# Semaphores of the chunked logit hand-off (liftT to lift_row to lift) shared by the Activation and SP queues

A Trainium2 kernel in raw Bass, reviewed for correctness before it was run.

## The reference

~~~python
import numpy as np
import jax
import jax.numpy as jnp
def _softmax(x, axis=-1):
    return jax.nn.softmax(x, axis=axis)
def _gelu(x):
    return jax.nn.gelu(x, approximate=True)
def _silu(x):
    return jax.nn.silu(x)
def _sigmoid(x):
    return jax.nn.sigmoid(x)
def _layernorm(x, axis=-1, eps=1e-05):
    m = jnp.mean(x, axis=axis, keepdims=True)
    v = jnp.var(x, axis=axis, keepdims=True)
    return (x - m) / jnp.sqrt(v + eps)
def _scatter_add(tgt, idx, src, axis=0):
    return tgt.at[idx].add(src)
def _segment_sum(src, seg, n):
    return jax.ops.segment_sum(src, seg, n)
kernel_name = 'mk_gnn_preln_d2_gnn_r32_e559c8'
def setup_inputs(seed: int=0):
    np.random.seed(seed)
    _w = jnp.asarray
    def _rec_inputs():
        import jax
        import jax.numpy as jnp
        _gk = jax.random.key(seed)
        x = -0.0003929 + 0.9999 * jax.random.normal(jax.random.fold_in(_gk, 1), (512, 1024), jnp.float32)
        src = jax.random.randint(jax.random.fold_in(_gk, 2), (8192,), 0, 512, jnp.int32)
        dst = jax.random.randint(jax.random.fold_in(_gk, 3), (8192,), 0, 512, jnp.int32)
        _o = jnp.argsort(dst, stable=True)
        src = src[_o]
        dst = dst[_o]
        edge_weight = jax.random.uniform(jax.random.fold_in(_gk, 12), (8192,), jnp.float32, 0.0, 0.999994)
        return (x, src, dst, edge_weight)
    x, src, dst, edge_weight = _rec_inputs()
    def _L0_gnn_setup():
        import jax, jax.numpy as jnp
        import numpy as np
        NH, NO = (128, 384)
        N = NH + NO
        E_HH, E_OO, E_HO = (256, 1280, 512)
        E = E_HH + E_OO + E_HO
        D = 1024
        key = jax.random.key(seed)
        ks = jax.random.split(key, 12)
        w = lambda k, s: jax.random.normal(k, s, jnp.float32) * 0.02
        return {'n_f': jax.random.normal(ks[0], (N, D), jnp.float32), 'W_hh': w(ks[1], (2 * D, D)), 'b_hh': jnp.zeros((D,), jnp.float32), 'W_oo': w(ks[2], (2 * D, D)), 'b_oo': jnp.zeros((D,), jnp.float32), 'W_ho': w(ks[3], (2 * D, D)), 'b_ho': jnp.zeros((D,), jnp.float32), 'W_a': w(ks[4], (D, 1)), 'b_a': jnp.zeros((1,), jnp.float32), 'W_hn': w(ks[5], (2 * D, D)), 'b_hn': jnp.zeros((D,), jnp.float32), 'W_on': w(ks[6], (2 * D, D)), 'b_on': jnp.zeros((D,), jnp.float32), 'edge_src': jax.random.randint(ks[7], (E,), 0, N, jnp.int32), 'edge_dst': jax.random.randint(ks[8], (E,), 0, N, jnp.int32)}
    _L0_gnn_all = _L0_gnn_setup()
    _L0_gnn_in = {k: v for k, v in _L0_gnn_all.items() if k in ('W_hh', 'b_hh', 'W_oo', 'b_oo', 'W_ho', 'b_ho', 'W_a', 'b_a', 'W_hn', 'b_hn', 'W_on', 'b_on')}
    del _L0_gnn_all
    def _L1_gnn_setup():
        import jax, jax.numpy as jnp
        import numpy as np
        N_NODES = 512
        N_EDGES = 4096
        D = 1024
        key = jax.random.key(seed)
        k_x, k_w, k_W, k_s, k_d = jax.random.split(key, 5)
        x = jax.random.normal(k_x, (N_NODES, D), dtype=jnp.float32)
        edge_w = jax.random.uniform(k_w, (N_EDGES,), dtype=jnp.float32)
        W = jax.random.normal(k_W, (D, D), dtype=jnp.float32) * (1.0 / np.sqrt(D))
        b = jnp.zeros((D,), dtype=jnp.float32)
        src = jax.random.randint(k_s, (N_EDGES,), 0, N_NODES)
        dst = jax.random.randint(k_d, (N_EDGES,), 0, N_NODES)
        return {'x': x, 'edge_w': edge_w, 'W': W, 'b': b, 'src': src, 'dst': dst}
    _L1_gnn_all = _L1_gnn_setup()
    _L1_gnn_in = {k: v for k, v in _L1_gnn_all.items() if k in ('W', 'b')}
    del _L1_gnn_all
    return {'x': x, 'src': src, 'dst': dst, 'edge_weight': edge_weight, 'L0_gnn_W_hh': _L0_gnn_in['W_hh'], 'L0_gnn_b_hh': _L0_gnn_in['b_hh'], 'L0_gnn_W_oo': _L0_gnn_in['W_oo'], 'L0_gnn_b_oo': _L0_gnn_in['b_oo'], 'L0_gnn_W_ho': _L0_gnn_in['W_ho'], 'L0_gnn_b_ho': _L0_gnn_in['b_ho'], 'L0_gnn_W_a': _L0_gnn_in['W_a'], 'L0_gnn_b_a': _L0_gnn_in['b_a'], 'L0_gnn_W_hn': _L0_gnn_in['W_hn'], 'L0_gnn_b_hn': _L0_gnn_in['b_hn'], 'L0_gnn_W_on': _L0_gnn_in['W_on'], 'L0_gnn_b_on': _L0_gnn_in['b_on'], 'L1_gnn_W': _L1_gnn_in['W'], 'L1_gnn_b': _L1_gnn_in['b']}
def reference(x, src, dst, edge_weight, L0_gnn_W_hh, L0_gnn_b_hh, L0_gnn_W_oo, L0_gnn_b_oo, L0_gnn_W_ho, L0_gnn_b_ho, L0_gnn_W_a, L0_gnn_b_a, L0_gnn_W_hn, L0_gnn_b_hn, L0_gnn_W_on, L0_gnn_b_on, L1_gnn_W, L1_gnn_b):
    import jax
    import jax.numpy as jnp
    def _L0_gnn_ref(n_f, W_hh, b_hh, W_oo, b_oo, W_ho, b_ho, W_a, b_a, W_hn, b_hn, W_on, b_on, edge_src, edge_dst):
        import jax, jax.numpy as jnp
        import numpy as np
        NH, NO = (128, 384)
        N = NH + NO
        E_HH, E_OO, E_HO = (256, 1280, 512)
        E = E_HH + E_OO + E_HO
        D = 1024
        feat = jnp.concatenate([n_f[edge_src], n_f[edge_dst]], axis=1)
        e_hh = jax.nn.relu(feat[:E_HH] @ W_hh + b_hh)
        e_oo = jax.nn.relu(feat[E_HH:E_HH + E_OO] @ W_oo + b_oo)
        e_ho = jax.nn.relu(feat[E_HH + E_OO:] @ W_ho + b_ho)
        e_f = jnp.concatenate([e_hh, e_oo, e_ho], axis=0)
        logit = (e_f @ W_a + b_a)[:, 0]
        m = jax.lax.stop_gradient(jax.ops.segment_max(logit, edge_dst, num_segments=N))
        ex = jnp.exp(logit - m[edge_dst])
        den = jax.ops.segment_sum(ex, edge_dst, num_segments=N)
        alpha = ex / den[edge_dst]
        z_f = jax.ops.segment_sum(alpha[:, None] * n_f[edge_src], edge_dst, num_segments=N)
        nf2 = jnp.concatenate([n_f, z_f], axis=1)
        h_new = jax.nn.relu(nf2[:NH] @ W_hn + b_hn)
        o_new = jax.nn.relu(nf2[NH:] @ W_on + b_on)
        return jnp.concatenate([h_new, o_new], axis=0)
    def _L1_gnn_ref(x, edge_w, W, b, src, dst):
        import jax, jax.numpy as jnp
        import numpy as np
        N_NODES = 512
        N_EDGES = 4096
        D = 1024
        n = x.shape[0]
        ones = jnp.ones_like(edge_w)
        w_out = jax.ops.segment_sum(edge_w, src, num_segments=n)
        w_in = jax.ops.segment_sum(edge_w, dst, num_segments=n)
        c = edge_w * jax.lax.rsqrt(w_out[src] * w_in[dst])
        deg_out = jnp.clip(jax.ops.segment_sum(ones, src, num_segments=n), 1.0)
        deg_in = jnp.clip(jax.ops.segment_sum(ones, dst, num_segments=n), 1.0)
        xs = x * jax.lax.rsqrt(deg_out)[:, None]
        msg = xs[src] * c[:, None]
        agg = jax.ops.segment_sum(msg, dst, num_segments=n)
        agg = agg * jax.lax.rsqrt(deg_in)[:, None]
        return jax.nn.relu(agg @ W + b)
    h = jnp.maximum(_layernorm(x, axis=-1), 0.0)
    x = x + _L0_gnn_ref(h, L0_gnn_W_hh, L0_gnn_b_hh, L0_gnn_W_oo, L0_gnn_b_oo, L0_gnn_W_ho, L0_gnn_b_ho, L0_gnn_W_a, L0_gnn_b_a, L0_gnn_W_hn, L0_gnn_b_hn, L0_gnn_W_on, L0_gnn_b_on, src, dst)
    h = jnp.maximum(_layernorm(x, axis=-1), 0.0)
    x = x + _L1_gnn_ref(h, edge_weight, L1_gnn_W, L1_gnn_b, src, dst)
    return x
_drawn_inputs = setup_inputs
def setup_inputs(seed=0):
    import zlib
    import numpy as np
    out = dict(_drawn_inputs(seed))
    spreads = {'L0_gnn_b_hh': (0.0, 2.0),
     'L0_gnn_b_oo': (0.0, 2.0),
     'L0_gnn_b_ho': (0.0, 0.8),
     'L0_gnn_b_hn': (0.0, 0.1),
     'L0_gnn_b_on': (0.0, 0.1),
     'L1_gnn_b': (0.0, 0.1)}
    factors = {'edge_weight': 38.599,
     'L0_gnn_W_hh': 8.0,
     'L0_gnn_W_oo': 8.0,
     'L0_gnn_W_ho': 6.522,
     'L0_gnn_W_a': 6.174,
     'L1_gnn_W': 3.171}
    for name, (base, spread) in spreads.items():
        noise = np.random.default_rng([zlib.crc32(name.encode()), seed]).standard_normal(out[name].shape)
        drawn = base * np.exp(spread * noise) if base else spread * noise
        out[name] = jnp.asarray(drawn.astype(out[name].dtype))
    for name, factor in factors.items():
        out[name] = (out[name] * factor).astype(out[name].dtype)
    return out
~~~

## The kernel before

This version failed with a semaphore race:

~~~text
SemaphoreRace: SP (I-352) increments semaphore 164:lift_out from 448 to 464 and is not ordered after Activation (I-1438)'s wait for it >= 448, which can be met by Activation (I-1432) (incremented it to 400), Activation (I-1433) (incremented it to 416), Activation (I-1434) (incremented it to 432), Activation (I-1435) (incremented it to 448) and also by Activation (I-1433) (incremented it to 416), Activation (I-1434) (incremented it to 432), Activation (I-1435) (incremented it to 448) and this update: on hardware the wait may pass after either.
~~~

Parts that the change does not touch are left out, as marked.

~~~python
from contextlib import ExitStack
import concourse.bass as bass
from concourse import mybir
from concourse.alu_op_type import AluOpType as ALU
ACT = mybir.ActivationFunctionType
AX = mybir.AxisListType
F32, F32R, BF16, F16 = mybir.dt.float32, mybir.dt.float32r, mybir.dt.bfloat16, mybir.dt.float16
F8, U8, I32 = mybir.dt.float8e4, mybir.dt.uint8, mybir.dt.int32
P = 128
EPS = 1e-5
TINY = 1e-30
BIG = float(2 ** 20)
MARK = 64.0
MARK_F8 = 2.0
TILE_HH, TILE_OO = 2, 12
BLOCK_H = 1
def tile_order(T):
    first = 16
    runs = [(0, first, T - first)]
    runs.append((T - first, TILE_OO, first - TILE_OO))
    runs.append((T - TILE_OO, TILE_HH, TILE_OO - TILE_HH))
    runs.append((T - TILE_HH, 0, TILE_HH))
    return runs
class Step:
    def __init__(self, eng, sem):
        self.eng, self.sem, self.n = eng, sem, 0
    def __call__(self, ins):
        self.n += 1
        ins.then_inc(self.sem, 1)
        self.eng.wait_ge(self.sem, self.n)
def build(nc, x, src, dst, edge_w, W_hh, b_hh, W_oo, b_oo, W_ho, b_ho, W_a, b_a, W_hn, b_hn, W_on, b_on,
          W_1, b_1, out):
    N, D = x.shape
    E = src.shape[0]
    B, K, T = N // P, D // P, E // P
    H = D // 2
    CT = 8
    NC = T // CT
    CE = CT * P
    RUNS = tile_order(T)
    TE = T - TILE_HH
    kind_of = lambda i: 0 if i < T - TILE_OO else 1
    kinds = [(W_ho, b_ho), (W_oo, b_oo)]
    UNITS = 2 * len(kinds)
    C_TOP = K * UNITS
    C_HH = C_TOP + 2 * K
    C_BOT = C_HH + 2 * K
    C_L1 = C_BOT + 2 * K
    C_END = C_L1 + K
    RAW = range(C_TOP, C_BOT)
    def split_no(c):
        return c if c < C_TOP else c - len(RAW)
    def chunk_of(n):
        return n if n < C_TOP else n + len(RAW)
    def chunk_rows(c):
        if c < C_TOP:
            u, k = c // K, c % K
            w, row = kinds[u // 2][0], (u % 2) * D + k * P
        elif C_HH <= c < C_BOT:
            w, row = W_hh, (c - C_HH) * P
        elif c < C_L1:
            bottom = c >= C_BOT
            q, k = (c - (C_BOT if bottom else C_TOP)) // K, c % K
            w, row = (W_hn if bool(q) != bottom else W_on), bottom * D + k * P
        else:
            w, row = W_1, (c - C_L1) * P
        return w[row:row + P, :]
    with ExitStack() as ctx:
        place = [(nc.sbuf_base + 31) // 32 * 32]
        size = {F32: 4, F32R: 4, I32: 4, BF16: 2, F16: 2, U8: 1}
        def sb(name, shape, dt, over=None):
            n = size[dt]
            for d in shape[1:]:
                n *= d
            at = place[0] if over is None else over
            t = nc.alloc_sbuf_tensor_at(name, shape, dt, offset=at)
            if over is None:
                place[0] += (n + 31) // 32 * 32
                assert place[0] <= nc.sbuf_usable_end, (name, place[0])
            return t, at
        def sem(name):
            return ctx.enter_context(nc.semaphore(name))
        banks = ctx.enter_context(nc.psum_tensor("banks", [P, 8 * H], F32))
        bank = [banks[:, i * H:(i + 1) * H] for i in range(8)]
        xf, at = sb("xf", [P, B, D], F32)
        STAGE = 8
        stage, _ = sb("stage", [P, STAGE, H], F32, over=at)
        fT_hi, at = sb("fT_hi", [P, K, N], F32R)
        fT_raw, _ = sb("fT_raw", [P, K, N], F32, over=at)
        fT_lo, _ = sb("fT_lo", [P, K, N], F32R)
        SLOTS = 4
        w_raw, at = sb("w_raw", [P, SLOTS, D], F32)
        out_stage, _ = sb("out_stage", [P, 8, H], F32, over=at)
        w_hi, at = sb("w_hi", [P, 4, D], F32R)
        w_lo, _ = sb("w_lo", [P, 4, D], F32R)
        RING = 4
        pair_size = 2 * (3 + 1) * N * 2
        pick_dst = [sb(f"pick_dst{r}", [P, 2, 3, N], BF16, over=at + r * pair_size)[0] for r in range(RING)]
        pick_src = [sb(f"pick_src{r}", [P, 2, N], BF16, over=at + r * pair_size + 2 * 3 * N * 2)[0]
                    for r in range(RING)]
        member, at = sb("member", [P, B, E], U8)
        hn_hi, _ = sb("hn_hi", [P, B, D], F32R, over=at)
        hn_lo, _ = sb("hn_lo", [P, B, D], F32R, over=at + B * D * 4)
        hf, _ = sb("hf", [P, B, D], F32, over=at + 2 * B * D * 4)
        adjwT, _ = sb("adjwT", [P, B, N], F32, over=at + 3 * B * D * 4)
        ROWS, REPS = 5, 6
        rows, at = sb("rows", [P, ROWS, 2, D], F32)
        dst_rep, _ = sb("dst_rep", [P, REPS, CE], I32, over=at)
        eye, _ = sb("eye", [P, B, N], BF16, over=at + REPS * CE * 4)
        adjT_hi, _ = sb("adjT_hi", [P, B, N], F32R, over=at + ROWS * 2 * D * 4 - 2 * B * N * 4)
        adjT_lo, _ = sb("adjT_lo", [P, B, N], F32R, over=at + ROWS * 2 * D * 4 - B * N * 4)
        h_edge, at = sb("h_edge", [P, 2, TILE_HH, D], F32)
        adj, _ = sb("adj", [P, B, N], F32, over=at)
        wa_rep, _ = sb("wa_rep", [P, D], F32)
        bias, at = sb("bias", [P, 2, D], F32)
        masked, _ = sb("masked", [P, CE], U8)
        lift, at = sb("lift", [P, CE], F32)
        tally, _ = sb("tally", [P, E // 2], U8, over=at)
        ids_row, _ = sb("ids_row", [T, 2, P], I32, over=at)
        ids_rowf, _ = sb("ids_rowf", [T, 3, P], F32, over=at + 2 * P * 4)
        e_part, at_e = sb("e_part", [P, 3, T], F32)
        pair_row, _ = sb("pair_row", [1, 3, T // 2], F32, over=at_e)
        nibble, _ = sb("nibble", [1, T // 8, 4], F32, over=at_e + 3 * T // 2 * 4)
        ident, _ = sb("ident", [P, P], F32)
        node_no, _ = sb("node_no", [P, N], F16)
        zeros, _ = sb("zeros", [P, P], BF16)
        ids_f, _ = sb("ids_f", [P, 3, T], F32)
        ids_i, _ = sb("ids_i", [P, 2, T], I32)
        node_id, _ = sb("node_id", [P, B], F32)
        w_part, _ = sb("w_part", [P, 3, T], F32, over=at_e)
        pair_end, _ = sb("pair_end", [P, T], BF16)
        tile_lo, _ = sb("tile_lo", [T, 2], F32)
        pair_word, _ = sb("pair_word", [1, T // 8], I32)
        w_col, at = sb("w_col", [P, T, 4], BF16)
        part16, _ = sb("part16", [P, T], BF16)
        rest, _ = sb("rest", [P, T], F32, over=at)
        at_w = at
        logit, at = sb("logit", [P, T], F32)
        ex, _ = sb("ex", [P, T], F32, over=at)
        lb, _ = sb("lb", [P, T], F32)
        lifted, _ = sb("lifted", [P, 2, 32], F32)
        liftT, _ = sb("liftT", [P, 2, 32], F32)
        me, _ = sb("me", [P, T], F32, over=at_w + T * 4)
        ba_rep, _ = sb("ba_rep", [P, 1], F32)
        ones_f, _ = sb("ones_f", [P, 1], F32)
        nhalf, _ = sb("nhalf", [P, B], F32)
        stats, _ = sb("stats", [P, B, 2, 6], F32)
        mv, _ = sb("mv", [P, B, 2], F32)
        veps, _ = sb("veps", [P, B], F32)
        rstd, _ = sb("rstd", [P, B], F32)
        count, _ = sb("count", [P, B, 2], F32)
        cmax, _ = sb("cmax", [P, B, NC], F32)
        deg_in, _ = sb("deg_in", [P, B], F32)
        deg_out, _ = sb("deg_out", [P, B], F32)
        wsum, _ = sb("wsum", [P, B], F32)
        w_out, _ = sb("w_out", [P, B], F32)
        f_dst, _ = sb("f_dst", [P, B], F32)
        f_src, _ = sb("f_src", [P, B], F32)
        rden, _ = sb("rden", [P, B], F32)
        mx, _ = sb("mx", [P, B], F32)
        mrest, _ = sb("mrest", [P, B], F32)
        mpart, _ = sb("mpart", [P, B, 3], BF16)
        table = [[nc.dram_tensor(f"table{k}{s}", [N, D], F32, kind="Internal").ap() for s in range(2)]
                 for k in range(3)]
        eye_row = nc.dram_tensor("eye_row", [N, N], BF16, kind="Internal").ap()
        h_row = nc.dram_tensor("h_row", [N, D], F32, kind="Internal").ap()
        lift_row = nc.dram_tensor("lift_row", [NC, CT, P], F32, kind="Internal").ap()
        h_out = sem("h_out"); hh_in = [[sem(f"hh_in{side}{r}") for r in range(TILE_HH)] for side in range(2)]; hhT_ready = sem("hhT_ready"); hh_raw_done = sem("hh_raw_done"); fT_raw_done = sem("fT_raw_done"); hh_logits = sem("hh_logits"); h_back = sem("h_back")
        words_ready = sem("words_ready"); x_in = [sem(f"x_in{b}") for b in range(B)]
        ids_in = sem("ids_in"); wa_in = sem("wa_in")
        dst_in = [sem(f"dst_in{s}") for s in range(REPS)]
        bias_in = [sem(f"bias_in{s}") for s in range(2)]
        w_in = [sem(f"w_in{s}") for s in range(SLOTS)]
        stored = [sem(f"stored{s}") for s in range(STAGE)]
        row_in = [sem(f"row_in{s}") for s in range(ROWS)]
        hi_done = sem("hi_done"); lo_done = sem("lo_done"); chunk_used = sem("chunk_used")
        bank_done = sem("bank_done"); evac = sem("evac")
        consts = sem("consts"); own = sem("dve_step"); consts2 = sem("pool_consts_own")
        idsf_ready = sem("idsf_ready"); idsT_ready = sem("idsT_ready"); ids_ready = sem("ids_ready")
        var_ready = sem("var_ready"); rstd_ready = sem("rstd_ready")
        h_pre = sem("h_pre"); h_ready = sem("h_ready"); hT_ready = sem("hT_ready")
        fT_hi_done = sem("fT_hi_done"); fT_lo_done = sem("fT_lo_done")
        member_done = sem("member_done"); count_done = sem("count_done"); edge_done = sem("edge_done")
        lift_ready = sem("lift_ready"); lift_out = sem("lift_out"); lift_in = sem("lift_in"); max_done = sem("max_done")
        pair_ready = sem("pair_ready"); odd_ready = sem("odd_ready"); eye_made = sem("eye_made"); eye_out = sem("eye_out"); src_in = [sem(f"src_in{r}") for r in range(RING)]; own_act = sem("act_step"); adj_done = sem("adj_done"); adj_full = sem("adj_full")
        adj_ready = sem("adj_ready"); adjT_done = sem("adjT_done"); adjwT_ready = sem("adjwT_ready")
        wsum_ready = sem("wsum_ready"); wdeg_ready = sem("wdeg_ready"); fac_ready = sem("fac_ready")
        mpart_ready = sem("mpart_ready"); me_done = sem("me_done"); arg_ready = sem("arg_ready"); ex_ready = sem("ex_ready")
        adjT_hi_done = sem("adjT_hi_done"); adjT_lo_done = sem("adjT_lo_done")
        hn_hi_done = sem("hn_hi_done"); hn_lo_done = sem("hn_lo_done")
        z_done = sem("z_done"); x_again = sem("x_again")
        x2_step = sem("x2_step"); t_ready = sem("t_ready"); out_ready = sem("out_ready")
        out_stored = sem("out_stored")
        TOP, HH, BOT, L1 = UNITS, UNITS + 1, UNITS + 2, UNITS + 3
        first_chunk = {TOP: C_TOP, HH: C_HH, BOT: C_BOT, L1: C_L1}
        done_before = {TOP: 7 * UNITS, HH: 7 * UNITS + 6, BOT: 7 * UNITS + 9, L1: 7 * UNITS + 15}
        def bank_ready(eng, unit, j):
            first, before = first_chunk.get(unit, K * unit), done_before.get(unit, 7 * unit)
            if unit == BOT:
                if j in (1, 7):
                    eng.wait_ge(chunk_used, first + (K if j == 1 else 2 * K))
                else:
                    eng.wait_ge(bank_done, before + max(j, 1))
            elif unit == TOP:
                if j in (1, 7):
                    eng.wait_ge(chunk_used, first + (2 * K if j == 1 else K))
                else:
                    eng.wait_ge(bank_done, before + (j - 1 if j > 1 else 6))
            elif j == (3 if unit == HH else 7):
                eng.wait_ge(chunk_used, first + (2 * K if unit == HH else K))
            else:
                eng.wait_ge(bank_done, before + j + 1)
        EDGES_BY = [0] * C_BOT
        for c in range(20, C_BOT):
            if c < 28:
                n = 2 * (c - 19)
            elif c < 32:
                n = 16 + c - 27
            elif c < 36:
                n = 20 + 2 * (c - 31)
            elif c < 44:
                n = 28 + 13 * (c - 35) // 8
            elif c < 52:
                n = 41 + 5 * (c - 43) // 8
            else:
                n = 46 + 16 * (c - 51) // 12
            EDGES_BY[c] = n
        LIFT_AFTER = (24, 28, 33, 38, 43, 53, 59)
        SEND_AFTER = (25, 29, 34, 39, 44, 54, 60)
        FETCH_AFTER = (26, 30, 35, 40, 45, 55, 61)
        MAX_AFTER = (27, 32, 37, 42, 47, 57)
        LAST_MAX = 8
        SP_LIFT = 7
        def send_lift(eng, c):
            eng.wait_ge(lift_ready, c + 1)
            for a in range(0, P, 32):
                eng.dma_start(lift_row[c, :, a:a + 32], liftT[a:a + CT, c % 2, :]).then_inc(lift_out, 16)
        def fetch_lift(eng, c):
            eng.wait_ge(lift_out, 16 * 4 * (c + 1))
            eng.wait_ge(count_done, 2 * B)
            if c >= 1:
                eng.wait_ge(max_done, B * c)
            eng.dma_start(lift[:, :], lift_row[c].rearrange("t p -> (t p)").partition_broadcast(P)).then_inc(lift_in, 16)
        block = ctx.enter_context(nc.Block())
        AB = ((0, 0), (0, 1), (1, 0))
        fT, wS, hn, adjT = (fT_hi, fT_lo), (w_hi, w_lo), (hn_hi, hn_lo), (adjT_hi, adjT_lo)
        @block.sync
        def _(sp):
            for b in range(B):
                sp.dma_start(xf[:, b, :], x[b * P:(b + 1) * P, :]).then_inc(x_in[b], 16)
            for a, arr in enumerate((src, dst, edge_w)):
                tgt = ids_row[:, a, :] if a < 2 else ids_rowf[:, a, :]
                for i0, t0, n in RUNS:
                    sp.dma_start(tgt[i0:i0 + n], arr[t0 * P:(t0 + n) * P].rearrange("(t p) -> t p", p=P)).then_inc(ids_in, 16)
            def load(c):
                if c - SLOTS in RAW:
                    sp.wait_ge(chunk_used, c - SLOTS + 1)
                elif c >= SLOTS:
                    sp.wait_ge(lo_done, split_no(c - SLOTS) + 1)
                sp.dma_start(w_raw[:, c % SLOTS, :], chunk_rows(c)).then_inc(w_in[c % SLOTS], 16)
            def load_bias(n, vec):
                sp.dma_start(bias[:, n % 2, :], vec.partition_broadcast(P)).then_inc(bias_in[n % 2], 16)
            LEAD = 7
            for c in range(SLOTS):
                load(c)
            sp.dma_start(wa_rep[:, :], W_a.rearrange("d o -> (d o)").partition_broadcast(P)).then_inc(wa_in, 16)
            sp.dma_start(ba_rep[:, :], b_a.partition_broadcast(P)).then_inc(wa_in, 16)
            load_bias(0, b_ho)
            load_bias(1, b_oo)
            sp.wait_ge(h_ready, B)
            sp.dma_start(h_row.rearrange("(b p) d -> p b d", p=P), xf[:, :, :]).then_inc(h_out, 16)
            for c in range(SLOTS, K + LEAD):
                load(c)
            for u in range(UNITS):
                for j in range(8):
                    e = 8 * u + j
                    sp.wait_ge(evac, e + 1)
                    m, n = j // 2, j % 2
                    sp.dma_start(table[u // 2][u % 2][m * P:(m + 1) * P, n * H:(n + 1) * H],
                                 stage[:, e % STAGE, :]).then_inc(stored[e % STAGE], 16)
                if u % 2 == 1:
                    load_bias(2 + u // 2, (b_hn, b_on)[u // 2])
                for c in range(K * (u + 1) + LEAD, K * (u + 2) + LEAD):
                    if c < C_TOP + SLOTS:
                        load(c)
            for c in range(C_TOP + SLOTS, C_HH + SLOTS):
                load(c)
            sp.wait_ge(evac, 8 * UNITS + 8)
            load_bias(4, b_hh)
            for c in range(C_HH + SLOTS, C_BOT + SLOTS):
                load(c)
            for c in range(SP_LIFT, NC):
                send_lift(sp, c)
                fetch_lift(sp, c)
            sp.wait_ge(me_done, 1)
            load_bias(5, b_1)
            sp.dma_start(hf[:, :, :], h_row.rearrange("(b p) d -> p b d", p=P)).then_inc(h_back, 16)
            sp.wait_ge(hn_lo_done, B)
            for c in range(C_BOT + SLOTS, C_BOT + K):
                load(c)
            for b in range(B):
                sp.dma_start(hf[:, b, :], x[b * P:(b + 1) * P, :]).then_inc(x_again, 16)
            for c in range(C_BOT + K, C_END):
                load(c)
            for j in range(8):
                m, n = j // 2, j % 2
                sp.wait_ge(out_ready, j + 1)
                sp.dma_start(out[m * P:(m + 1) * P, n * H:(n + 1) * H], out_stage[:, j, :]).then_inc(out_stored, 16)
            sp.wait_ge(out_stored, 16 * 8)
        @block.gpsimd
        def _(pool):
            pool.memset(ident[:, :], 0.0).then_inc(consts2, 1)
            pool.iota(node_no[:, :], [[1, N]], base=0, channel_multiplier=0,
                      allow_small_or_imprecise_dtypes=True).then_inc(consts, 1)
            pool.iota(node_id[:, :], [[P, B]], base=0, channel_multiplier=1,
                      allow_small_or_imprecise_dtypes=True).then_inc(consts, 1)
            pool.memset(ones_f[:, :], 1.0).then_inc(consts, 1)
            pool.memset(zeros[:, :], 0.0).then_inc(consts, 1)
            pool.memset(nhalf[:, :], -0.5).then_inc(consts, 1)
            pool.wait_ge(consts2, 1)
            pool.affine_select(out=ident[:, :], in_=ident[:, :], compare_op=ALU.not_equal, fill=1.0, base=0,
                               pattern=[[-1, P]], channel_multiplier=1).then_inc(consts, 1)
            pool.wait_ge(consts, 6)
            def power(n, dst_t, src_t, ready, done):
                pool.wait_ge(ready, n)
                pool.tensor_tensor(dst_t[:, :], src_t[:, :], nhalf[:, :], ALU.pow).then_inc(done, 1)
            power(1, rstd, veps, var_ready, rstd_ready)
            pool.wait_ge(ids_ready, 1)
            def fetch(i):
                kind, slot = kind_of(i), i % ROWS
                if i >= ROWS:
                    pool.wait_ge(edge_done, i - ROWS + 1)
                for side in range(2):
                    pool.indirect_dma_start(out=rows[:, slot, side, :], out_offset=None, in_=table[kind][side],
                                            in_offset=bass.IndirectOffsetOnAxis(ap=ids_i[:, side, i:i + 1], axis=0)
                                            ).then_inc(row_in[slot], 16)
            def tables_stored(kind):
                for s in range(STAGE):
                    pool.wait_ge(stored[s], 16 * 2 * (kind + 1))
            pool.wait_ge(h_out, 16)
            for side in range(2):
                for r in range(TILE_HH):
                    i = TE + r
                    pool.indirect_dma_start(out=h_edge[:, side, r, :], out_offset=None, in_=h_row,
                                            in_offset=bass.IndirectOffsetOnAxis(ap=ids_i[:, side, i:i + 1], axis=0)
                                            ).then_inc(hh_in[side][r], 16)
            def fetch_one_hot(pair, first_pair):
                slot = pair % RING
                if first_pair + pair >= RING:
                    pool.wait_ge(adj_done, first_pair + pair - (RING - 1))
                pool.indirect_dma_start(out=pick_src[slot][:, 0, :], out_offset=None, in_=eye_row,
                                        in_offset=bass.IndirectOffsetOnAxis(ap=ids_i[:, 0, 2 * pair:2 * pair + 1], axis=0)
                                        ).then_inc(src_in[slot], 16)
            tables_stored(0)
            pool.wait_ge(eye_out, 16)
            for i in range(TE):
                if i and kind_of(i) != kind_of(i - 1):
                    tables_stored(kind_of(i))
                fetch(i)
            pool.wait_ge(hh_logits, TILE_HH)
            for pair in range(T // 2):
                fetch_one_hot(pair, 0)
            power(1, f_dst, wsum, wsum_ready, fac_ready)
            power(1, f_src, w_out, wdeg_ready, fac_ready)
            for pair in range(T // 2):
                fetch_one_hot(pair, T // 2)
            for n in range(B):
                power(2 + n, rstd, veps, var_ready, rstd_ready)
        @block.scalar
        def _(act):
            def dst_rep_load(c):
                i0 = c * CT
                for p0, t0, n in RUNS:
                    a, z = max(i0, p0), min(i0 + CT, p0 + n)
                    if a < z:
                        t = t0 + a - p0
                        act.dma_start(dst_rep[:, c % REPS, (a - i0) * P:(z - i0) * P],
                                      dst[t * P:(t + z - a) * P].partition_broadcast(P)).then_inc(dst_in[c % REPS], 16)
            def hi(c):
                n = split_no(c)
                act.wait_ge(w_in[c % SLOTS], 16 * (c // SLOTS + 1))
                if n >= 4:
                    act.wait_ge(chunk_used, chunk_of(n - 4) + 1)
                act.activation(w_hi[:, n % 4, :], w_raw[:, c % SLOTS, :], ACT.Copy).then_inc(hi_done, 1)
            hi(0)
            for b in range(B):
                act.wait_ge(h_pre, b + 1)
                act.activation(xf[:, b, :], xf[:, b, :], ACT.Relu).then_inc(h_ready, 1)
            hi(1)
            for f in range(K):
                act.wait_ge(hT_ready, f + 1)
                act.activation(fT_hi[:, f, :], bank[f][:, :], ACT.Copy).then_inc(fT_hi_done, 1)
            hi(2)
            for c in range(REPS):
                dst_rep_load(c)
            hi(3)
            def evacuate(u):
                if u == 0:
                    act.wait_ge(h_out, 16)
                for j in range(8):
                    e = 8 * u + j
                    bank_ready(act, u, j)
                    if e >= STAGE:
                        act.wait_ge(stored[e % STAGE], 16 * (e // STAGE))
                    act.activation(stage[:, e % STAGE, :], bank[j][:, :], ACT.Copy).then_inc(evac, 1)
            def count_nodes(half, b):
                act.wait_ge(member_done, (half + 1) * NC // 2)
                if half or b:
                    act.wait_ge(count_done, half * B + b)
                act.activation(tally[:, :], member[:, b, half * (E // 2):(half + 1) * (E // 2)], ACT.Copy,
                               accum_out=count[:, b, half:half + 1]).then_inc(count_done, 1)
            def keep_edges(side):
                for g in range(K // 2):
                    act.wait_ge(hhT_ready, side * (K // 2) + g + 1)
                    act.activation(fT_raw[:, 2 * g:2 * g + 2, side * 2 * P:(side + 1) * 2 * P],
                                   bank[4 + g].rearrange("p (f e) -> p f e", f=2), ACT.Copy).then_inc(hh_raw_done, 1)
            sends = {after: c for c, after in enumerate(SEND_AFTER)}
            fetches = {after: c for c, after in enumerate(FETCH_AFTER)}
            for c in range(4, C_BOT):
                if c == C_HH + 4:
                    act.wait_ge(chunk_used, C_HH)
                    keep_edges(0)
                if c == C_HH + 8:
                    keep_edges(1)
                if c not in RAW:
                    hi(c)
                if c == 5:
                    act.wait_ge(eye_made, 1)
                    act.dma_start(eye_row.rearrange("(b p) n -> p b n", p=P), eye[:, :, :]).then_inc(eye_out, 16)
                if c == 11:
                    for r in range(REPS, NC):
                        act.wait_ge(member_done, r - REPS + 1)
                        dst_rep_load(r)
                if c in (11, 27):
                    evacuate((c - 11) // K)
                if c in (15, 16, 17, 18):
                    count_nodes(0, c - 15)
                if c in (20, 21, 22, 23):
                    count_nodes(1, c - 20)
# ... lines 440 to 460 left out
            EARLY = 3
# ... lines 462 to 468 left out
            for pair in range(EARLY, T // 2):
                pick(pair, (1,), T // 2)
                if pair % CT == CT - 1:
                    act.wait_ge(h_back, 16)
                    b = pair // CT
                    act.activation(hn_hi[:, b, :], hf[:, b, :], ACT.Copy).then_inc(hn_hi_done, 1)
            for s in range(B):
# ... lines 476 to 498 left out
        def _(dve):
# ... lines 500 to 507 left out
            def dst_loads(c):
                total = 0
                for cc in range(c % REPS, c + 1, REPS):
                    for p0, t0, n in RUNS:
                        total += max(cc * CT, p0) < min(cc * CT + CT, p0 + n)
                return total
            def norm_stats(blocks, arrived=None):
# ... lines 515 to 577 left out
            def lift_chunk(c):
                a, z = c * CT, (c + 1) * CT
                dve.wait_ge(edge_done, min(z, TE))
                if c == NC - 1:
                    dve.wait_ge(hh_logits, TILE_HH)
                step(dve.tensor_scalar(lb[:, a:z], logit[:, a:z], ba_rep[:, 0:1], None, ALU.add))
                step(dve.tensor_scalar(lifted[:, c % 2, 0:CT], lb[:, a:z], BIG, None, ALU.add))
                if c >= 2:
                    dve.wait_ge(lift_out, 16 * 4 * (c - 1))
                dve.transpose(liftT[:, c % 2, :], lifted[:, c % 2, :]).then_inc(lift_ready, 1)
            def chunk_max(c):
                dve.wait_ge(lift_in, 16 * (c + 1))
                for b in range(B):
                    if c or b:
                        dve.wait_ge(max_done, B * c + b)
                    dve.tensor_tensor_reduce(masked[:, :], lift[:, :], member[:, b, c * CE:(c + 1) * CE], 1.0 / MARK, 0.0,
                                             ALU.mult, ALU.max, cmax[:, b, c:c + 1]).then_inc(max_done, 1)
            def evacuate(u):
                kind = u // 2
# ... lines 597 to 615 left out
            def keep_top(banks):
                for j in banks:
                    m, n = j // 2, j % 2
                    bank_ready(dve, TOP, j)
                    dve.tensor_tensor(xf[:, m, n * H:(n + 1) * H], bank[j][:, :],
                                      bias[:, 0 if m < BLOCK_H else 1, n * H:(n + 1) * H], ALU.add).then_inc(evac, 1)
            lifts = {after: c for c, after in enumerate(LIFT_AFTER)}
            maxes = {after: c for c, after in enumerate(MAX_AFTER)}
# ... lines 624 to 676 left out
            words = [dve.value_load(pair_word[0:1, q:q + 1], min_val=0, max_val=16 ** 4 - 1) for q in range(T // 8)]
            lift_chunk(NC - 1)
            chunk_max(NC - 2)
            for pair in range(T // 2):
                spread(words[pair // 4], pair, w_part, 0)
                if pair == LAST_MAX:
                    chunk_max(NC - 1)
            dve.wait_ge(max_done, B * NC)
            step(dve.tensor_reduce(mx[:, :], cmax[:, :, :], AX.X, ALU.max))
            left = mx
            for k in range(3):
                ins = dve.tensor_copy(mpart[:, :, k], left[:, :])
                if k == 2:
                    ins.then_inc(mpart_ready, 1)
                else:
                    step(ins)
                    step(dve.tensor_tensor(mrest[:, :], left[:, :], mpart[:, :, k], ALU.subtract))
# ... lines 694 to 792 left out
        def _(pe):
# ... lines 794 to 826 left out
            ALL = range(8)
# ... lines 828 to 848 left out
            def transpose_edges(side):
                for r in range(TILE_HH):
                    pe.wait_ge(hh_in[side][r], 16)
                for g in range(K // 2):
                    if side == 0:
                        pe.wait_ge(evac, 8 * UNITS + g + 3)
                    else:
                        pe.wait_ge(hh_raw_done, g + 1)
                    for i in range(2):
# ... lines 858 to 936 left out
            def features(order, n_adj, n_hn, first_layer):
                for i, s in enumerate(order):
                    pe.wait_ge(adjT_lo_done, n_adj + (s + 1 if i == 0 or n_adj == 0 else B))
                    pe.wait_ge(hn_lo_done, n_hn + i + 1)
                    for f in range(K):
# ... lines 942 to 976 left out
_INS = ["x", "src", "dst", "edge_weight", "L0_gnn_W_hh", "L0_gnn_b_hh", "L0_gnn_W_oo", "L0_gnn_b_oo", "L0_gnn_W_ho",
        "L0_gnn_b_ho", "L0_gnn_W_a", "L0_gnn_b_a", "L0_gnn_W_hn", "L0_gnn_b_hn", "L0_gnn_W_on", "L0_gnn_b_on",
        "L1_gnn_W", "L1_gnn_b"]
def kernel(**inputs):
# ... lines 981 to 986 left out
    for name in _INS:
        a = _np.ascontiguousarray(inputs[name])
        arrays[f"in_{name}_dram"] = a
        args.append(nc.dram_tensor(f"in_{name}_dram", a.shape, _mybir.dt.from_np(a.dtype), kind="ExternalInput").ap())
    out = nc.dram_tensor("out_0_dram", inputs["x"].shape, _mybir.dt.float32, kind="ExternalOutput").ap()
# ... lines 992 to 995 left out
~~~

## The change

The segment-max path sends eight chunks of lifted logits through a DRAM row and broadcasts each one back to all partitions. Activation handles chunks 0 to 6 and SP handles chunk 7. The change gives the stores of the last chunk a semaphore of their own, `last_out`, and makes the last fetch wait on it. `lift_out` then counts only stores from the Activation queue, and Activation's wait for chunk 6 can be met by those stores alone.

~~~diff
--- before.py
+++ after.py
@@ -180,9 +180,9 @@
         var_ready = sem("var_ready"); rstd_ready = sem("rstd_ready")
         h_pre = sem("h_pre"); h_ready = sem("h_ready"); hT_ready = sem("hT_ready")
         fT_hi_done = sem("fT_hi_done"); fT_lo_done = sem("fT_lo_done")
         member_done = sem("member_done"); count_done = sem("count_done"); edge_done = sem("edge_done")
-        lift_ready = sem("lift_ready"); lift_out = sem("lift_out"); lift_in = sem("lift_in"); max_done = sem("max_done")
+        lift_ready = sem("lift_ready"); lift_out = sem("lift_out"); last_out = sem("last_out"); lift_in = sem("lift_in"); max_done = sem("max_done")
         pair_ready = sem("pair_ready"); odd_ready = sem("odd_ready"); eye_made = sem("eye_made"); eye_out = sem("eye_out"); src_in = [sem(f"src_in{r}") for r in range(RING)]; own_act = sem("act_step"); adj_done = sem("adj_done"); adj_full = sem("adj_full")
         adj_ready = sem("adj_ready"); adjT_done = sem("adjT_done"); adjwT_ready = sem("adjwT_ready")
         wsum_ready = sem("wsum_ready"); wdeg_ready = sem("wdeg_ready"); fac_ready = sem("fac_ready")
         mpart_ready = sem("mpart_ready"); me_done = sem("me_done"); arg_ready = sem("arg_ready"); ex_ready = sem("ex_ready")
@@ -233,11 +233,12 @@
         SP_LIFT = 7
         def send_lift(eng, c):
             eng.wait_ge(lift_ready, c + 1)
             for a in range(0, P, 32):
-                eng.dma_start(lift_row[c, :, a:a + 32], liftT[a:a + CT, c % 2, :]).then_inc(lift_out, 16)
+                eng.dma_start(lift_row[c, :, a:a + 32], liftT[a:a + CT, c % 2, :]).then_inc(
+                    lift_out if c < NC - 1 else last_out, 16)
         def fetch_lift(eng, c):
-            eng.wait_ge(lift_out, 16 * 4 * (c + 1))
+            eng.wait_ge(*((lift_out, 16 * 4 * (c + 1)) if c < NC - 1 else (last_out, 16 * 4)))
             eng.wait_ge(count_done, 2 * B)
             if c >= 1:
                 eng.wait_ge(max_done, B * c)
             eng.dma_start(lift[:, :], lift_row[c].rearrange("t p -> (t p)").partition_broadcast(P)).then_inc(lift_in, 16)
~~~

## The check

The check is the build for the chip, then a run in the instruction-level simulator with its race detector on. The run must end, and the outputs must be finite and agree with the reference within bounds. The ways it can end:

A. it passes
B. a data race: two accesses to the same memory (SBUF, PSUM or DRAM) that nothing orders, a PSUM bank conflict among them
C. a semaphore race: a wait that different increments can meet, or an increment or clear that is not ordered with a wait and can change what the wait sees
D. deadlock or hang: instructions wait on each other for ever, whether the build finds the cycle, the simulator stops, or the run times out
E. NaN or inf turns up in an output or on the way
F. wrong values: finite, but they differ from the reference by more than the check allows
G. a read of memory that was never written or still holds another tile's data, or an access out of bounds
H. the build refuses the kernel: no space, an operand or instruction that the hardware rules do not allow, or a check of the builder such as low-precision accumulation
I. the chip stops the program with an error

## The review, before the run

Sizes: E = 8192, so T = 64, CT = 8 and NC = 8. `SEND_AFTER` and `FETCH_AFTER` hold seven entries each, so Activation sends and fetches chunks 0..6. `range(SP_LIFT, NC)` is chunk 7 alone, on SP.

**`lift_out`.** It now receives 7 × 4 × 16 = 448, all from Activation. Chunk c's fetch waits for 64(c+1), at most 448, which is the final value. Every send of c+1 follows the fetch of c in Activation's program: sends fall at 25, 29, 34, 39, 44, 54, 60 and fetches at 26, 30, 35, 40, 45, 55, 61. No store of chunk c+1 can therefore replace a missing store of chunk c. The foreign increment from 448 to 464 is gone.

**DVE's waits on `lift_out`.** `dve.wait_ge(lift_out, 16 * 4 * (c - 1))` peaks at 384 for c = 7, which chunks 0..5 supply. Chunk 6's stores are issued only after Activation has seen 384, so they cannot stand in for an earlier store. No visible wait needs 512, which `lift_out` can no longer reach.

**`last_out`.** Four stores of 16 make 64, and the only wait is for 64, the final value. All four stores must have landed before it passes. `c < NC - 1` selects the same semaphore in `send_lift` and `fetch_lift`. The conditional tuple unpacks into two arguments.

**`liftT`.** Chunk 7 writes half 1 after chunk 5's stores are complete (the 384 wait). SP reads it after `lift_ready` >= 8, which the transpose raises. Nothing visible rewrites it afterwards.

**`lift_row[7]`.** SP writes it and SP reads it, with the full `last_out` wait between. Rows of different chunks are disjoint.

**`lift` and `lift_in`.** SP's fetch waits `max_done` >= 28. That means `chunk_max(6)` has finished, and `chunk_max(6)` itself waited `lift_in` >= 112. So the increment from 112 to 128 is ordered after the wait for 112, and the overwrite of `lift` comes after its last reader. DVE raises `max_done` past 28 only after `lift_in` >= 128, hence after SP's wait. The tally overlay on `lift` is closed by `count_done` >= 8.

**Progress.** The reported race shows SP already reaching its first chunk-7 store. DVE runs `lift_chunk(NC - 1)`, then `chunk_max(NC - 2)`, and enters `chunk_max(NC - 1)` after pair 8. SP needs the first two of these to fetch chunk 7, and both precede DVE's last wait. Activation's fetch 6 needs `max_done` >= 24. That comes from `chunk_max(5)`, scheduled after 57, ahead of fetch 6 at 61. No cycle appears.

**Buffers reused after the hand-off.** `hf` lies over slots 0 and 1 of `rows`, because 2·B·D·4 = 32768 equals the size of `member`. It is loaded after `me_done`, which should follow the complete maximum and hence every edge. `hn_hi` lies over `member`, and its writer waits `h_back`, which is issued after `me_done`. The `x_again` load into `hf` waits `hn_lo_done` >= B. These orderings look sound.

**Resources and build.** The semaphore list grows to 99 names. The report numbers `lift_out`, the 65th name, 164, so one more stays well under the 256 the Trainium skill's overview page gives per NeuronCore. No tensor, shape or dtype changes.

**Numerics.** The same bytes are moved, so the arithmetic of the maximum is unchanged.

**Least trusted place.** The code after the chunk-7 hand-off deserves the least trust. The earlier run stopped at the first SP store, so the tail was not exercised there: the `me_done` chain, the second one-hot pass, and the waits on `x_again` and `h_back`. Much of it is not shown. If those hidden waits count partial values of `x_again`, which takes four DMAs with no wait between them, a second semaphore race would surface. Nothing visible shows this.

Chances: A 0.77, B 0.05, C 0.06, D 0.04, E 0.01, F 0.04, G 0.01, H 0.01, I 0.01.

Forecast: A

## The result

The version passed the check. It also gave the right result on a Trainium2 chip.

## Why

**The fault that was there.** Before the change, all stores of lifted logits raised `lift_out`. Activation stores chunks 0 to 6, four stores of 16 each, so its total is 7 × 64 = 448. Its fetch of chunk 6 waits for exactly that: `16 * 4 * (c + 1)` with c = 6. SP's first store of chunk 7 raised the same semaphore from 448 to 464, as the report says.

Nothing ordered that store behind Activation's wait. In `send_lift` SP waits only at `eng.wait_ge(lift_ready, c + 1)`, that is `lift_ready` >= 8, and the report shows that SP's earlier waits do not order the store either. DVE raises it after waiting for `lift_out` >= 384, which chunks 0 to 5 supply. So three chunk-6 stores (432) and one SP store could also make 448. The fetch could then read `lift_row[6]` with 32 of its 128 columns not yet written. The Trainium skill's DMA page gives the mechanism: two DMAs in flight on one semaphore can fill each other's count.

**Why `lift_out` holds now.** It ends at 448 and only Activation's stores raise it. Chunk c's fetch precedes chunk c+1's send in Activation's order, as the `SEND_AFTER` and `FETCH_AFTER` entries show. A wait for 64(c+1) can therefore be met only by the stores of chunks 0 to c. DVE's wait reaches at most 384. Chunk 6's stores are issued after Activation has itself seen 384, so they cannot replace an earlier store.

**Why `last_out` holds.** Four stores give 64, and `(last_out, 16 * 4)` waits for all of it. One condition, `c < NC - 1`, selects the semaphore in both functions.

**Why `lift_in` may still be shared.** Activation raises it to 112 and SP to 128. SP's fetch first passes `eng.wait_ge(max_done, B * c)`, 28 for c = 7. DVE reaches 28 only when `chunk_max(6)` has finished, and that began with a wait for `lift_in` >= 112. The increment to 128 is thus ordered after that wait. The same line keeps SP from overwriting `lift` before the last reader of chunk 6 is done.

**Why it ends.** On DVE, `lift_chunk(NC - 1)` comes first, then `chunk_max(NC - 2)`, then `chunk_max(NC - 1)` inside the pair loop. SP's send needs the first and its fetch needs the second. Of the three, only the third waits for SP's chunk-7 DMAs.

**Slips that would have broken it (not run).**
- Moving only the stores to `last_out` would leave the fetch of chunk 7 waiting for `lift_out` >= 512, while the total is 448. SP would hang there.
- Writing `c < NC - 2` in both places would put chunks 6 and 7 on `last_out`. Activation's wait for 64 could again be met in part by SP's stores.
- Dropping the `max_done` wait from the fetch would move the same fault to `lift_in` and let SP overwrite `lift` while it is read.

**What the runs decide.** The two versions differ only in this semaphore. The earlier one failed with the race on `lift_out`; this one passed and was right on a chip. That settles that this sharing was the fault reported and that the separation cures it. It does not show that wrong data was ever read before: the report speaks of what a wait could be met by. Nor does it say by how much the left-out waits after `me_done` are safe, only that the detector found no fault in them.

## On a chip

The one right result on a chip shows the timings of that run. The Trainium skill's DMA page says a DMA's increments come from up to 16 engines that finish independently; that no mix of them can meet a `lift_out` or `last_out` wait early rests on the code: Activation's and SP's waits are each the full total of the stores issued so far on that semaphore, and each value DVE waits for is one that Activation waits for before it issues a later store.

## The review in hindsight

The forecast was right. The deciding step was "The foreign increment from 448 to 464 is gone", backed by the totals: 448 and 64 are both final values, and each semaphore has one queue raising it. The check of `lift_in`, the other semaphore that both queues raise in the code shown, closed the most likely repeat of the fault by way of `max_done` >= 28.

One step is loose. Under Progress it says of `chunk_max(5)`: "scheduled after 57, ahead of fetch 6 at 61". The 57 indexes DVE's schedule and the 61 Activation's, and positions on two engines give no order. A sounder argument, as far as the code is shown, is that `chunk_max(5)` itself waits on `lift_in` only up to fetch 5, which Activation issues before fetch 6, and that DVE's first wait for fetch 6 is in `chunk_max(NC - 2)`. The conclusion stands.

The least trusted place, the tail after the chunk-7 hand-off, turned out clean in the run.

## What to carry to other kernels

When two queues raise one semaphore, look at each wait below the final total and ask whether the other queue's increment can arrive before that wait has passed. If nothing orders it, give one queue a semaphore of its own, and change the stores and the wait together so that the new count is reachable. Ask the same of each queue's own later DMAs on the semaphore it keeps, since they too can fill a count early. Then check every other semaphore the two queues still share: here `lift_in` was safe only because `max_done` stands between the wait for 112 and the foreign increment.
